# A change to a kernel

A Trainium2 kernel in raw Bass. Each change is traced through the code before it is run; then its result is given, and at the end why.

## The inputs

The reference program's inputs, by name, type and shape:

~~~text
x: float32 [16, 512, 128]
adj: float32 [512, 512]
L0_gnn_alpha_train: float32 [512]
L0_gnn_w: float32 [128, 128]
L0_gnn_d: float32 [128]
L0_gnn_fc_in_w: float32 [128, 128]
L0_gnn_fc_in_b: float32 [128]
L1_gnn_W1: float32 [128, 128]
L1_gnn_b1: float32 [128]
L1_gnn_W2: float32 [128, 128]
L1_gnn_b2: float32 [128]
~~~

## The kernel

This version passes the check below. Parts that the changes do not touch are left out, as marked.

~~~python
import math
import numpy as np
import concourse.bass as bass
from concourse import mybir
from contextlib import ExitStack
F32 = mybir.dt.float32
ALU = mybir.AluOpType
ACT = mybir.ActivationFunctionType
AX = mybir.AxisListType
P = 128
N = 512
T = N // P
# ... lines 13 to 19 left out
PACKED = [b for b in LEVELS if b < P]
# ... lines 21 to 25 left out
BIG = 1024.0
CHAIN = 8
PANEL = 16
SPARK = 1e-16
# ... lines 30 to 36 stand in the diff
INV = 7
def shape_constants():
    p = np.arange(P)
# ... lines 40 to 63 left out
class Chain:
    def __init__(self, eng, sem):
        self.eng, self.sem, self.n = eng, sem, 0
# ... lines 67 to 74 left out
    def mark(self, ins):
        self.post(ins)
        return self.n
    def wait(self, number):
        self.eng.wait_ge(self.sem, number)
# ... lines 80 to 86 left out
def wide(ap, n):
    return ap.unsqueeze(2).broadcast_to([ap.shape[0], ap.shape[1], n])
def eig_gnn(nc, x, adj, alpha, w, d, fcw, fcb, W1, b1, W2, b2, consts, out, stop=99):
    ctx = ExitStack()
    with ctx:
        def sb(name, shape):
            return ctx.enter_context(nc.sbuf_tensor(name, shape, F32))
        def sem(name):
# ... lines 95 to 101 stand in the diff
        base4 = sb("base4", [P, 3 * len(LEVELS) + 1, T])
        own = sb("own", [P, len(PACKED) + 1, P])
        sib = sb("sib", [P, INV, P])
        upper = sb("upper", [P, P])
        lower = sb("lower", [P, P])
        before = sb("before", [P, T, N])
# ... lines 108 to 122 left out
        wTd = sb("wTd", [P, D])
        fcwT = sb("fcwT", [P, D])
        cI = sb("cI", [P, P])
# ... lines 126 to 132 stand in the diff
        m3 = UR[:, T * N:2 * T * N].rearrange("p (t n) -> p t n", t=T)
        pairs = UR[:, :].rearrange("p (t n s) -> p t n s", t=T, s=2)
        flat = UR[:, :].rearrange("p (t m) -> p t m", t=T)
# ... lines 136 to 138 left out
        am = sb("am", [P, N + 8])
        qrow = sb("qrow", [P, N])
        small = sb("small", [P, 64])
        eye = big[:, 4608:5120].rearrange("p (a b) -> p a b", a=2)
        Vt = big[:, 2048:4096].rearrange("p (t n) -> p t n", t=T)
        lam = sb("lam", [P, T])
        junk = big[:, 4096:4608]
        cw = sb("cw", [P, 40])
# ... lines 147 to 158 left out
        degrees_ready = sem("degrees_ready")
        degree_roots_ready = sem("degree_roots_ready")
        inverse_roots_ready = sem("inverse_roots_ready")
# ... lines 162 to 175 stand in the diff
        rq_ready = sem("rq_ready")
        ucn_ready = sem("ucn_ready")
        bq_ready = sem("bq_ready")
# ... lines 179 to 196 left out
        panel_ready = sem("panel_ready")
        panel_copied = sem("panel_copied")
# ... lines 199 to 214 left out
        householder_chain = sem("householder_chain")
# ... lines 216 to 296 left out
        rows = [hT[:, i * 540:i * 540 + N + 2] for i in range(15)]
# ... lines 298 to 317 left out
        def back_unit(u):
            grp, m = u // T, u % T
            return grp, m, slice(grp * N, (grp + 1) * N)
# ... lines 321 to 336 left out
        def window(b, j):
            wl = max(b, P)
            w0 = j * P // wl * wl
            return slice(w0, w0 + wl)
        NOTE = small[:, 23:24]
        S0, RN, Q, RQ, HK, RB, SG, GT, GZ, INVB, NINVB, U1, TMP, P0, BETAQ, RB0, HAL = (small[:, i:i + 1] for i in range(17))
        NA, CY = small[:, 44:49], small[:, 50:52]
        XN, N2, AL = (NA[:, i:i + 1] for i in (2, 3, 4))
        corr, y, z, ucN, tcol, y0, acorr, yq = (c4[:, i, :] for i in range(8))
# ... lines 346 to 359 stand in the diff
            return slice((k + 1) // P, T)
        def window_of(k):
            tp = (k + 1) // P
            return tp, T - tp, (k + 1) % P
        def panels():
            for kb in range(PANEL, N - 1, PANEL):
                tp, n_on, pp = window_of(kb)
# ... lines 367 to 373 stand in the diff
                first_pair[k], current[k] = kb, (i + 1) % 2
        panel_at = {kb: (i, tp, n_on) for i, (kb, tp, n_on) in enumerate(panels())}
        narrow_from = next(k for k in range(N) if window_of(k)[1] == 1)
        last_wide = max(kb for kb in panel_at if panel_at[kb][2] > 1)
        ready_number, copied_number, rest_number = {}, {}, {}
        for kb, (index, t0, n0) in panel_at.items():
# ... lines 380 to 395 stand in the diff
            if kb in panel_at and k - kb < steps_of(panel_at[kb][2]):
                return (kb, k - kb) + panel_at[kb]
            return None
        def column_of(k, tiles, s):
            return pairs[:, tiles, k, s]
# ... lines 401 to 418 left out
        Mrow, AH = before, notafter
# ... lines 420 to 430 left out
        def _(sp):
# ... lines 432 to 448 left out
            sp.dma_start(own[:, :, :], consts["c_own"].rearrange("p (a b) -> p a b", a=len(PACKED) + 1)).then_inc(masks_loaded, 16)
# ... lines 450 to 453 left out
            for dst, name in ((before[:, :, :], "c_before"), (notafter[:, :, :], "c_notafter")):
# ... lines 455 to 458 left out
            for u in range(GROUPS * T):
                grp, m, cols = back_unit(u)
                sp.wait_ge(result_ready, 4 * (u + 1))
                sp.dma_start(out[4 * grp:4 * grp + 4, m * P:(m + 1) * P, :].rearrange("b p d -> p b d"),
                             xs[:, m, cols].rearrange("p (b d) -> p b d", b=4)).then_inc(result_written, 16)
            sp.wait_ge(result_written, 16 * GROUPS * T)
        @block.tensor
        def _(pe):
# ... lines 467 to 486 left out
            def euler():
                n = 0
                tile = lambda m: slice(m * P, (m + 1) * P)
# ... lines 490 to 539 left out
                for at, mat, width, since in ((1, Mt, 1, 0), (2, M2t, 1, 0), (3, M3t, 3, 0), (6, M3t, 3, 3)):
                    pe.wait_ge(euler_stored, n)
                    for m in range(T):
                        for j in range(T):
                            last = nc.tensor.matmul(ps[6 + n % 2][:, m * width:(m + 1) * width], mat[:, j, tile(m)],
                                                    ones_chain[:, j, since:since + width], start=(j == 0), stop=(j == T - 1))
# ... lines 546 to 568 left out
                for grp in range(4):
                    cols = slice(grp * N, (grp + 1) * N)
# ... lines 571 to 592 left out
                    for third in (2, 1, 0):
                        for m in range(T):
                            pe.wait_ge(euler_stored, n if m == 0 else n - 1)
                            if third < 2:
                                for j in range(T):
                                    nc.tensor.matmul(ps[6 + n % 2][:, :], M3t[:, j, tile(m)], h[:, j, cols] if third else middle[:, j, :],
                                                     start=(j == 0), stop=False)
                                    yield
                            if third == 0:
                                nc.tensor.matmul(ps[6 + n % 2][:, :].rearrange("p (b d) -> p b d", b=4), ident[:, 0:P],
                                                 offset_field[:, m:m + 1, :].broadcast_to([P, 4, D]), start=False, stop=False)
                            for i in range(4):
                                for r in range(STEP3):
                                    last = nc.tensor.matmul(ps[6 + n % 2][:, tile(i)], Zt[r][i][:, tile(m)], terms[STEP3 * third + r],
                                                            start=(third == 2 and r == 0), stop=(r == STEP3 - 1 and (third == 2 or i == 3)))
# ... lines 608 to 612 left out
            def reflected_product(k):
                tp, n_on, pp = window_of(k)
# ... lines 615 to 617 left out
                else:
                    pe.wait_ge(zq_ready, k + 1)
                    nc.tensor.matmul(ps[4][:, 64:66], z[:, 0:1].broadcast_to([P, P]), flat[:, tp, 2 * k:2 * k + 4:3],
                                     start=True, stop=True).then_inc(s_ready, 1)
            def keep_clock(halves):
                for _ in range(halves):
                    nc.tensor.matmul(ps[1][:, 0:2 * P].rearrange("p (a d) -> p a d", a=2), ident[:, 0:P],
                                     ident[:, 0:P].unsqueeze(1).broadcast_to([P, 2, P]), start=True, stop=True)
            state = euler()
            adds_done = 0
            for k in range(N - 1):
                tp, n_on, pp = window_of(k)
                first, npend = first_pair[k], k - first_pair[k]
                final = k == N - 2
                x_of = lambda j: pairs[:, j, k, 1:2]
                one = ident[:, pp:pp + 1]
                over = lambda col: col.broadcast_to([P, P])
                switched = k and current[k] != current[k - 1]
                def pivot_row():
                    if npend:
                        pe.wait_ge(r_ready, k)
                        nc.tensor.matmul(ps[4][:, 0:2 * npend], over(one), flat[:, tp, 2 * first:2 * k],
# ... lines 640 to 649 stand in the diff
                pe.wait_ge(x_ready, k + 1)
                if k and k <= narrow_from:
                    pe.wait_ge(zq_ready, k)
                if k:
                    pe.wait_ge(u_ready, k)
                for j in range(tp, T):
                    last = nc.tensor.matmul(ps[2][:, 0:2 * npend + 3], over(x_of(j)), flat[:, j, 2 * first:2 * k + 3],
                                            start=(j == tp), stop=(j == T - 1))
                last.then_inc(dots_ready, 1)
# ... lines 659 to 670 stand in the diff
                    tile_product(T - 1).then_inc(products_ready, 1)
                else:
# ... lines 673 to 679 stand in the diff
                        nc.tensor.matmul(ps[3][:, 0:1], narrow_mats[current[k]], x_of(tp),
                                         start=True, stop=True).then_inc(y0_ready, 1)
                    pivot_row()
                for _ in range(euler_units(k)[1]):
                    next(state, None)
                keep_clock(halves_of[k][1])
                stage = panel_stage(k)
# ... lines 687 to 693 stand in the diff
                        pe.wait_ge(r_ready, k)
                        if copied_before[kb]:
                            pe.wait_ge(panel_copied, copied_before[kb])
                        for j in range(t0, T):
                            last = nc.tensor.transpose(ps[5][0:2 * PANEL, j * P:(j + 1) * P],
                                                       flat[:, j, 2 * (kb - PANEL):2 * kb], ident[:, 0:P])
                        last.then_inc(panel_ready, 1)
                    if step == 1:
                        pe.wait_ge(panel_copied, copied_number[kb, "rows", 0])
                        nc.tensor.matmul(ps[5][0:2 * PANEL, cols], swap[:, :], panel_rows[0][:, cols],
                                         start=True, stop=True).then_inc(panel_ready, 1)
                    if n0 > 1:
                        if 0 <= step - 2 < n0:
# ... lines 707 to 718 stand in the diff
                                         start=True, stop=True).then_inc(panel_ready, 1)
                        adds_done += 1
                if final:
# ... lines 722 to 725 left out
                else:
                    pe.wait_ge(y_done, k + 1)
                    nc.tensor.matmul(ps[3][:, 8:10], over(y[:, 0:1]), flat[:, tp, 2 * k + 1:2 * k + 3],
# ... lines 729 to 750 left out
            def reflector_products():
                one = ident[:, 0:P]
                pe.wait_ge(triangles_ready, 2 * T)
                for s in range(INV):
# ... lines 755 to 757 left out
                    for grp in range(T):
                        o = slice(grp * P, (grp + 1) * P)
# ... lines 760 to 764 left out
                    for grp in range(T):
                        o = slice(grp * P, (grp + 1) * P)
# ... lines 767 to 774 left out
                for grp in range(T):
                    mine = slice(grp * P, (grp + 1) * P)
# ... lines 777 to 795 left out
            def coupling_rows(li):
                b = LEVELS[li]
                pe.wait_ge(couplings_z_ready, li + 1)
                if b < P:
                    nw = T * b
                    nc.tensor.matmul(ps[0][:, 0:nw], own[:, li, :], own_rhs[:, 0:nw], start=True, stop=True)
                    nc.tensor.matmul(ps[1][:, 0:nw], own[:, li, :], own_rhs[:, nw:2 * nw],
# ... lines 803 to 807 left out
            for li, b in enumerate(LEVELS):
# ... lines 809 to 813 left out
                if packed:
                    for i, bank in enumerate((ps[0], ps[2], ps[3])):
                        pe.wait_ge(permutation_ready, 3 * li + i + 1)
                        nc.tensor.matmul(bank[:, 0:nw], own[:, li, :], own_rhs[:, i * nw:(i + 1) * nw],
# ... lines 818 to 867 left out
                if not final:
                    pe.wait_ge(basis_t_stored, li + 1)
                    if packed:
                        last = nc.tensor.matmul(ps[2][:, 0:nw], own[:, li, :], coupled_basis[:, 0:nw], start=True, stop=True)
                    else:
                        for w0, wl, js in windows(b):
                            win = slice(w0, w0 + wl)
# ... lines 875 to 896 left out
                for w0, wl, js in windows(b):
                    win = slice(w0, w0 + wl)
                    for j in js:
                        for i in js:
                            lhs, rhs = (m3, A) if final else (A, m3)
# ... lines 902 to 906 left out
            def back(u):
                grp, m, cols = back_unit(u)
# ... lines 909 to 912 left out
                for j in range(T):
                    last = nc.tensor.matmul(ps[6 + u % 2][:, :], A[:, j, m * P:(m + 1) * P], h[:, j, cols],
# ... lines 915 to 952 left out
        def _(pool):
            z = Chain(pool, pool_chain)
            z.post(nc.gpsimd.memset(UR[:, :], 0.0))
# ... lines 956 to 964 left out
                units = nc.gpsimd.tensor_copy(pairs[:, t, t * P:(t + 1) * P, 0], ident[:, 0:P])
            units.then_inc(pairs_zeroed, 1)
            ts(cI[:, :], ident[:, 0:P], (1.0 - DT) / DT, None, ALU.mult)
# ... lines 968 to 974 stand in the diff
                ts(dcol[:, :], dcol[:, :], 0.0, 1.0, ALU.max, ALU.min).then_inc(constants_ready, 1)
                pool.wait_ge(gate_ready, 1)
                yield
                for j in range(T):
                    mine = slice(j * P, (j + 1) * P)
# ... lines 980 to 996 left out
            for k in range(N - 1):
                pool.wait_ge(root_ready, 2 * k + 2)
                z(ts(SG, AL, 0.0, 0.5, ALU.is_ge, ALU.subtract))
                tt(HAL, AL, SG, ALU.mult).then_inc(signs_ready, 1)
                z(ts(GZ, XN, 0.0, 0.5, ALU.is_le, ALU.subtract))
                tt(P0, GZ, SG, ALU.mult).then_inc(signs_ready, 1)
                ts(GT, XN, 0.0, None, ALU.is_gt).then_inc(signs_ready, 1)
                if k < N - 2:
                    pool.wait_ge(beta_ready, k + 1)
                    pool.wait_ge(signs_ready, 3 * k + 3)
                    z(tt(U1, AL, erow[:, k:k + 1], ALU.subtract))
# ... lines 1008 to 1013 left out
                if k % PANEL == PANEL - 1:
# ... lines 1015 to 1018 left out
            four = lambda m: m.unsqueeze(1).broadcast_to([P, T, P])
# ... lines 1020 to 1038 left out
        def _(act):
# ... lines 1040 to 1072 left out
            def euler():
                n = 0
                tile = lambda m: slice(m * P, (m + 1) * P)
# ... lines 1076 to 1112 left out
                for at, width in ((1, 1), (2, 1), (3, 3), (6, 3)):
# ... lines 1114 to 1116 left out
                    nc.scalar.activation(ones_chain[:, :, at:at + width], ps[6 + n % 2][:, 0:T * width].rearrange("p (t v) -> p t v", t=T),
# ... lines 1118 to 1132 left out
                for grp in range(4):
                    cols = slice(grp * N, (grp + 1) * N)
# ... lines 1135 to 1142 left out
                    for third in (2, 1, 0):
                        for m in range(T):
                            for _ in range(3 if third == 2 else 7):
                                yield
                            act.wait_ge(euler_ready, n + 1)
                            nc.scalar.activation(middle[:, m, :] if third == 1 else h[:, m, cols], ps[6 + n % 2][:, :],
# ... lines 1149 to 1151 left out
            def pair_mask(k):
                tp, n_on, pp = window_of(k)
                if pp < P - 1:
                    nc.scalar.activation(pair_masks[:, tp, :], lower[:, pp:pp + 2][:, ::-1], ACT.Copy).then_inc(masks_ready, 1)
                else:
                    nc.scalar.activation(pair_masks[:, tp + 1, 0:1], lower[:, 0:1], ACT.Copy).then_inc(masks_ready, 1)
            def panel_copy(k, what):
                stage = panel_stage(k)
# ... lines 1160 to 1207 stand in the diff
                if npend:
# ... lines 1209 to 1215 stand in the diff
                    nc.scalar.activation(pairs[:, tp, N - 1, 0:1], ident[:, 0:1], ACT.Copy, scale=0.0).then_inc(unit_cleared, 1)
                if k and window_of(k - 1)[0] != tp:
                    nc.scalar.activation(pairs[:, tp - 1, k, 0:1], ident[:, 0:1], ACT.Copy, scale=0.0)
                if not final:
# ... lines 1220 to 1223 left out
                        nc.scalar.activation(yq[:, 0:1], y[:, 0:1], ACT.Copy, scale=RQ).then_inc(yq_ready, 1)
                    if n_on > 1:
                        special = 0 if after else 1
# ... lines 1227 to 1236 stand in the diff
                        if special + 1 < n_on:
                            more = n_on - special - 1
                            nc.scalar.activation(tcol2[:, special + 1:n_on, :], y[:, special + 1:n_on].unsqueeze(2).broadcast_to([P, more, 2]),
# ... lines 1240 to 1248 left out
                    nc.scalar.activation(pairs[:, tp, k, 0:1], ident[:, pp:pp + 1], ACT.Identity, scale=U1,
                                         bias=pairs[:, tp, k, 0:1]).then_inc(u_ready, 1)
# ... lines 1251 to 1300 left out
            for j in range(T):
                nc.scalar.activation(Vt[:, j, :].rearrange("p (a b) -> p a b", a=T),
                                     ones[:, :].unsqueeze(1).broadcast_to([P, T, P]), ACT.Copy, scale=0.0).then_inc(vt_zeroed, 1)
# ... lines 1304 to 1309 left out
            for li, b in enumerate(LEVELS):
                act.wait_ge(z_squares_ready, li + 1)
                used = slice(1, min(T * b, N) + 1)
                nc.scalar.activation(rows[9][:, used], rows[4][:, used], ACT.Sqrt).then_inc(z_roots_ready, 1)
# ... lines 1314 to 1337 left out
                for i in range(T):
                    win = window(b, i)
                    last = nc.scalar.activation(A[:, i, win], ps[4 + i][:, win], ACT.Copy)
# ... lines 1341 to 1348 left out
            def unit_squares(u):
                grp, m, cols = back_unit(u)
                act.wait_ge(means_ready, u + 1)
                for i in range(4):
                    mine = slice(m * C + grp * N + i * D, m * C + grp * N + (i + 1) * D)
# ... lines 1354 to 1358 left out
            for n in range(B + 2):
# ... lines 1360 to 1364 left out
                if 2 <= n < 2 + T:
                    i = n - 2
                    act.wait_ge(vectors_transposed, i + 1)
                    nc.scalar.activation(A[:, i, :], ps[6 + i % 2][:, :], ACT.Copy).then_inc(vectors_t_stored, 1)
# ... lines 1369 to 1377 left out
        def _(dve):
# ... lines 1379 to 1390 left out
            c(tt(dgv, rs, dg, ALU.subtract))
# ... lines 1392 to 1404 left out
            c.post(ts(dd, pos, 1.0, None, ALU.subtract))
            half = c4[:, 12, :]
            c(ts(half, dis, -0.5, None, ALU.mult))
            for m in range(T):
                dve.wait_ge(adj_transposed, m + 1)
                c.post(tt(whole[:, m, :], ps[1 + m][:, :], m1[:, m, :], ALU.add))
            c.sync()
            dve.wait_ge(inverse_roots_row_ready, 1)
            for j in range(T):
                c.post(stt(out=whole[:, j, :], in0=whole[:, j, :], scalar=half[:, j:j + 1],
                           in1=ps[0][:, :], op0=ALU.mult, op1=ALU.mult))
            c.sync()
            for j in range(T):
                stt(out=whole[:, j, j * P:(j + 1) * P], in0=ident[:, 0:P],
                    scalar=dd[:, j:j + 1], in1=whole[:, j, j * P:(j + 1) * P],
                    op0=ALU.mult, op1=ALU.add).then_inc(rest_ready, 1)
# ... lines 1421 to 1423 left out
            dve.wait_ge(rest_ready, T)
            h_.post(nc.vector.tensor_copy(small[:, 40:41], whole[:, 0, 0:1]))
            h_.post(nc.vector.tensor_copy(pairs[:, 1:T, 0, :], whole[:, 1:T, 0:1].broadcast_to([P, T - 1, 2])))
            h_.post(tt(pairs[:, 0, 0, 0:1], whole[:, 0, 0:1], lower[:, 1:2], ALU.mult))
            h_.post(stt(out=pairs[:, 0, 0, 1:2], in0=whole[:, 0, 0:1], scalar=lower[:, 0:1], in1=sparks[:, 1, 1:2],
# ... lines 1429 to 1446 stand in the diff
                return h_.mark(stt(out=space[:, 0:2 * npend].rearrange("p (l s) -> p l s", s=2),
                                   in0=pairs[:, T - 1, first:first + npend, :], scalar=1.0, in1=swapped,
                                   op0=ALU.mult, op1=ALU.mult, accum_out=out[:, 0:1]))
            def next_column(k):
                first, npend = first_pair[k], k - first_pair[k]
                dve.wait_ge(pivot_row_ready, k)
                h_.wait(narrow_sum(acorr, first, npend, ps[4], am[:, 216:432]))
                at = k + 1 - (T - 1) * P
                return tt(AH[:, T - 1:T, k], narrow_mats[current[k]][:, at:at + 1], acorr[:, 0:1], ALU.add)
            def next_reflected(k):
                tp, n_on, pp = window_of(k)
                on, here = slice(tp, T), slice(0, n_on)
                dve.wait_ge(yq_ready, k + 1)
                dve.wait_ge(bq_ready, k + 1)
                stt(out=z[:, 0:1] if n_on == 1 else column_of(k, on, 1), in0=AH[:, on, k], scalar=BETAQ, in1=yq[:, here],
                    op0=ALU.mult, op1=ALU.subtract).then_inc(zq_ready, 1)
            def reflected_dot(k):
                tp, n_on, pp = window_of(k)
                on = slice(tp, T)
                if n_on > 1:
                    dve.wait_ge(zq_ready, k + 1)
                    dve.wait_ge(u_ready, k + 1)
                    stt(out=am[:, 508:508 + n_on], in0=column_of(k, on, 1), scalar=1.0, in1=column_of(k, on, 0),
                        op0=ALU.mult, op1=ALU.mult, accum_out=SPART).then_inc(z_ready, 1)
            state = {"added": 0}
            def half_dot(k):
                dve.wait_ge(s_ready, k)
                return h_.mark(ts(HK, ps[4][:, 64:65], RQ, -0.5, ALU.mult, ALU.mult))
            def inverse_root(k):
                dve.wait_ge(root_ready, 2 * k + 1)
                return h_.mark(nc.vector.reciprocal(RB0, S0))
            def reflected_pair(k, npend, has_hk):
                tb, nb, _ = window_of(k - 1)
                h_.wait(has_hk)
                has_fix = h_.mark(stt(out=ps[2][:, 2 * npend - 1:2 * npend], in0=NA[:, 0:1], scalar=HK,
                                      in1=NA[:, 1:2] if nb > 1 else ps[4][:, 65:66], op0=ALU.mult, op1=ALU.add))
                stt(out=column_of(k - 1, slice(tb, T), 1), in0=column_of(k - 1, slice(tb, T), 0), scalar=HK,
                    in1=column_of(k - 1, slice(tb, T), 1) if nb > 1 else z[:, 0:1],
                    op0=ALU.mult, op1=ALU.add).then_inc(r_ready, 1)
                return has_fix
            def panel_rests(k):
                stage = panel_stage(k)
# ... lines 1489 to 1501 stand in the diff
                first, npend = first_pair[k], k - first_pair[k]
# ... lines 1503 to 1513 stand in the diff
                if k:
                    has_hk = half_dot(k)
                dve.wait_ge(root_ready, 2 * k + 2)
                if k:
                    has_fix = reflected_pair(k, npend, has_hk)
                h_.wait(inverse)
                has_rn = h_.mark(stt(out=RN, in0=N2, scalar=RB0, in1=S0, op0=ALU.mult, op1=ALU.add))
                if npend:
                    dve.wait_ge(r_ready, k)
                    h_.wait(has_fix)
                    has_products = products(on, n_on, first, npend, ps[2], am[:, 0:216])
                h_.wait(has_rn)
                has_rb = h_.mark(nc.vector.reciprocal(RB, RN))
                dve.wait_ge(signs_ready, 3 * k + 1)
                has_q = h_.mark(stt(out=Q, in0=RN, scalar=HAL, in1=N2, op0=ALU.mult, op1=ALU.add))
                h_.wait(has_rb)
                dve.wait_ge(signs_ready, 3 * k + 2)
                stt(out=INVB, in0=P0, scalar=8.0, in1=RB, op0=ALU.mult, op1=ALU.mult).then_inc(invb_ready, 1)
                if npend:
                    dve.wait_ge(pivot_row_ready, k)
                    has_column = products(on, n_on, first, npend, ps[4], am[:, 216:432])
                    h_.wait(has_products)
                panel_rests(k)
                dve.wait_ge(product_parts_ready, k + 1)
                summed(y[:, here], n_on, npend, am[:, 0:216]).then_inc(y_done, 1)
# ... lines 1539 to 1541 left out
                stt(out=am[:, 504:504 + n_on], in0=y[:, here], scalar=1.0, in1=x_now,
                    op0=ALU.mult, op1=ALU.mult, accum_out=CY[:, 0:1]).then_inc(y_ready, 1)
                h_.wait(has_q)
                nc.vector.reciprocal(RQ, Q).then_inc(rq_ready, 1)
                has_ninvb = h_.mark(stt(out=NINVB, in0=P0, scalar=-8.0, in1=RB, op0=ALU.mult, op1=ALU.mult))
# ... lines 1547 to 1549 left out
                stt(out=uc2[:, here, :], in0=pairs[:, on, k, 1:2].broadcast_to([P, n_on, 2]), scalar=RQ, in1=pair_masks[:, on, :],
                    op0=ALU.mult, op1=ALU.mult).then_inc(ucn_ready, 1)
                dve.wait_ge(column_parts_ready, k + 1)
                if npend:
                    h_.wait(has_column)
                h_.post(summed(AH[:, on, k], n_on, npend, am[:, 216:432]))
                dve.wait_ge(cy_ready, k + 1)
                h_.wait(has_ninvb)
                has_tmp = h_.mark(stt(out=TMP, in0=NINVB, scalar=ps[3][:, 8:9], in1=ps[3][:, 9:10], op0=ALU.mult, op1=ALU.add))
                h_.wait(has_tmp)
# ... lines 1560 to 1562 left out
                off = on_next.start - tp
                stt(out=pairs[:, on_next, k + 1, :], in0=uc2[:, off:n_on, :], scalar=TMP, in1=tcol2[:, off:n_on, :],
                    op0=ALU.mult, op1=ALU.add).then_inc(x_ready, 1)
            def narrow_column(k):
                tp, n_on, pp = window_of(k)
                first, npend = first_pair[k], k - first_pair[k]
                final = k == N - 2
                x_now = column_of(k, slice(tp, T), 1)
# ... lines 1571 to 1576 left out
                if stage and stage[1] == 3:
                    kb, step, index, t0, n0 = stage
                    dve.wait_ge(panel_ready, ready_number[kb, 2])
                    tt(narrow_mats[(index + 1) % 2], narrow_mats[index % 2], ps[5][:, (T - 1) * P:N], ALU.add).then_inc(panel_added, 1)
                    state["added"] += 1
                if current[k] != current[k - 1]:
# ... lines 1583 to 1586 left out
                has_fix = reflected_pair(k, npend, has_hk)
                h_.wait(inverse)
                has_rn = h_.mark(stt(out=RN, in0=N2, scalar=RB0, in1=S0, op0=ALU.mult, op1=ALU.add))
                if not final:
                    dve.wait_ge(r_ready, k)
                    h_.wait(has_fix)
                    has_corr = narrow_sum(corr, first, npend, ps[2], am[:, 0:216])
                h_.wait(has_rn)
                has_rb = h_.mark(nc.vector.reciprocal(RB, RN))
                dve.wait_ge(signs_ready, 3 * k + 1)
                has_q = h_.mark(stt(out=Q, in0=RN, scalar=HAL, in1=N2, op0=ALU.mult, op1=ALU.add))
                if not final:
                    h_.wait(has_corr)
# ... lines 1600 to 1602 left out
                h_.wait(has_rb)
                has_ninvb = h_.mark(stt(out=NINVB, in0=P0, scalar=-8.0, in1=RB, op0=ALU.mult, op1=ALU.mult))
# ... lines 1605 to 1607 left out
                h_.wait(has_q)
                nc.vector.reciprocal(RQ, Q).then_inc(rq_ready, 1)
                masks = lower[:, pp:pp + 2][:, ::-1]
                h_.wait(has_ninvb)
                has_mb = h_.mark(tt(MBS, masks, NINVB.broadcast_to([P, 2]), ALU.mult))
                dve.wait_ge(rq_ready, k + 1)
                dve.wait_ge(x_ready, k + 1)
                stt(out=ucN[:, 0:2], in0=x_now[:, 0:1].broadcast_to([P, 2]), scalar=RQ, in1=masks,
                    op0=ALU.mult, op1=ALU.mult).then_inc(ucn_ready, 1)
                h_.wait(has_mb)
# ... lines 1618 to 1621 left out
                h_.wait(has_ninvb)
                has_tmp = h_.mark(stt(out=TMP, in0=NINVB, scalar=ps[3][:, 8:9], in1=ps[3][:, 9:10], op0=ALU.mult, op1=ALU.add))
                h_.wait(has_tmp)
                dve.wait_ge(ucn_ready, k + 1)
                stt(out=pairs[:, tp, k + 1, :], in0=ucN[:, 0:2], scalar=TMP, in1=tcol[:, 0:2],
                    op0=ALU.mult, op1=ALU.subtract).then_inc(x_ready, 1)
# ... lines 1628 to 1653 left out
            for j in range(T):
                first = max(j * P, 1)
# ... lines 1656 to 1664 left out
            h_.wait(has_products)
# ... lines 1666 to 1673 left out
            h_.wait(has_diagonals)
# ... lines 1675 to 1777 left out
            for li, b in enumerate(LEVELS):
# ... lines 1779 to 2016 left out
                def secular(at, left, right_gap, keep_bounds):
# ... lines 2018 to 2034 left out
                    g.wait(has_sum1)
# ... lines 2036 to 2042 left out
                    g.wait(has_ends)
# ... lines 2044 to 2047 left out
                    g.wait(has_sum2)
# ... lines 2049 to 2055 left out
                    g.wait(has_left)
                    g.post(tt(H, to_left, bb, ALU.mult))
                    has_distances = g.mark(tt(x2, bb, x2, ALU.subtract))
                    g.wait(has_side)
# ... lines 2060 to 2062 left out
                    g.wait(has_distances)
# ... lines 2064 to 2067 left out
                    g.wait(has_sum3)
                    g.post(tt(sum3, H, sum3, ALU.mult))
                    g.wait(has_products)
# ... lines 2071 to 2168 left out
            def back_sums(u):
                grp, m, cols = back_unit(u)
# ... lines 2171 to 2182 left out
            def unit_result(u):
                grp, m, cols = back_unit(u)
# ... lines 2185 to 2197 left out
            for n in range(B + 2):
# ... lines 2199 to 2203 left out
                if 1 <= n <= B:
                    dve.wait_ge(mlp_ready, n)
                    tt(h[:, :, (n - 1) * D:n * D], ps[4 + (n + 1) % 2][:, :].rearrange("p (m d) -> p m d", m=T),
                       b2_r[:, :].unsqueeze(1).broadcast_to([P, T, D]), ALU.add).then_inc(mlp_stored, 1)
# ... lines 2208 to 2235 left out
~~~

## The check

Each version is built for the chip and then run in the instruction-level simulator with its race detector on. The run must end, and the outputs must be finite and agree with the reference within bounds. A version can fail by a data race, a semaphore race, a deadlock, NaN or inf, wrong values, a read of memory that it has not written, or a refusal by the build. The simulator fills memory that was never written with NaN and refuses most reads of bytes that still belong to an earlier tile.

## Change 1, to the kernel above

~~~diff
--- before.py
+++ after.py
@@ -30,7 +30,7 @@
 STEP3 = 3
 EULER_GROUPS = 127
 EULER_UNITS = 551
-PARTS = 3
+PARTS = 1
 NORMS_AT_ONCE = 2
 NEWTON = 5
 SAFE = 2.0 ** -12
@@ -95,7 +95,7 @@
             return ctx.enter_context(nc.semaphore(name))
         ps = [ctx.enter_context(nc.psum_tensor(f"ps{i}", [P, N], F32)) for i in range(8)]
         ident = sb("ident", [P, P + 1])
-        big = sb("big", [P, 2 * PARTS * T * N // 2])
+        big = sb("big", [P, 6144])
         iota = big[:, 5632:6144]
         G = sb("G", [P, STEPS, P])
         leafsel = big[:, 5120:5632]
@@ -126,7 +126,7 @@
         sparks = sb("sparks", [P, P, 2])
         swap = sb("swap", [2 * PANEL, 2 * PANEL])
         A = big[:, 0:2048].rearrange("p (t n) -> p t n", t=T)
-        whole = big[:, 3072:5120].rearrange("p (t n) -> p t n", t=T)
+        whole = A
         AsT = sb("AsT", [P, T, N])
         UR = sb("UR", [P, 2 * T * N])
         U = UR[:, 0:T * N].rearrange("p (t n) -> p t n", t=T)
@@ -162,14 +162,11 @@
         inverse_roots_row_ready = sem("inverse_roots_row_ready")
         pairs_zeroed = sem("pairs_zeroed")
         x_ready = sem("x_ready")
-        split_ready = sem("split_ready")
-        x_copied = sem("x_copied")
         column_parts_ready = sem("column_parts_ready")
         products_ready = sem("products_ready")
         product_parts_ready = sem("product_parts_ready")
         masks_ready = sem("masks_ready")
         rest_ready = sem("rest_ready")
-        part_stored = sem("part_stored")
         panel_rest = sem("panel_rest")
         root_ready = sem("root_ready")
         r_ready = sem("r_ready")
@@ -346,14 +343,8 @@
         MB, SPART, MBS = small[:, 32:33], small[:, 33:34], small[:, 34:36]
         scratch = [junk[:, :], eye[:, :, :].rearrange("p a b -> p (a b)"), leafsel[:, :], iota[:, :]]
         panel_rows = [junk_a[0:2 * PANEL, :], qrow[0:2 * PANEL, :]]
-        in_halves = big[:, :].bitcast(BF16).rearrange("p (b q t n) -> p b q t n", b=2, q=PARTS, t=T)
-        parts = [in_halves[:, i] for i in range(2)]
-        narrow_mats = [own[:, i, :] for i in range(2)]
-        own16 = own[:, 2, :].bitcast(BF16)
-        ident16 = own16[:, 0:P]
-        pairs16 = UR[:, :].bitcast(BF16).rearrange("p (t n s h) -> p t n s h", t=T, s=2, h=2)
-        xsp = cw[:, 0:12].rearrange("p (t c) -> p t c", c=3)
-        xsp16 = cw[:, 0:12].bitcast(BF16).rearrange("p (t c h) -> p t c h", c=3, h=2)
+        parts = [big[:, 2048 * i:2048 * (i + 1)].rearrange("p (t n) -> p t n", t=T) for i in range(2)]
+        narrow_mats = [m[:, T - 1, (T - 1) * P:N] for m in parts]
         pair_masks, uc2, tcol2 = (cw[:, 12 + 8 * i:20 + 8 * i].rearrange("p (t s) -> p t s", s=2) for i in range(3))
         banks = [ps[0], ps[1], ps[5]]
         def tiles_on(k):
@@ -367,7 +358,7 @@
                 if kb + steps_of(n_on) < N - 1:
                     yield kb, tp, n_on
         def steps_of(n_on):
-            return 5 + n_on if n_on > 1 else 4
+            return 3 + n_on if n_on > 1 else 4
         first_pair, current = [0] * N, [0] * N
         for i, (kb, tp, n_on) in enumerate(panels()):
             for k in range(kb + steps_of(n_on), N):
@@ -380,16 +371,10 @@
             for step in range(steps_of(n0)):
                 if step < 2 or step - 2 < n0:
                     ready_number[kb, step] = len(ready_number) + 1
-                if n0 > 1 and 0 <= step - 5 < n0:
-                    copied_number[kb, "second", step - 5] = len(copied_number) + 1
                 if step in (1, 2):
                     copied_number[kb, "rows", step - 1] = len(copied_number) + 1
                 if n0 > 1 and 0 <= step - 3 < n0:
-                    copied_number[kb, "first", step - 3] = len(copied_number) + 1
-                if n0 > 1 and 0 <= step - 5 < n0:
-                    rest_number[kb, "third", step - 5] = len(rest_number) + 1
-                if n0 > 1 and 0 <= step - 4 < n0:
-                    rest_number[kb, "second", step - 4] = len(rest_number) + 1
+                    rest_number[kb, step - 3] = len(rest_number) + 1
         copied_before = {kb: copied_number[kb, "rows", 0] - 1 for kb in panel_at}
         def panel_stage(k):
             kb = k - k % PANEL
@@ -640,10 +625,8 @@
                                          start=True, stop=True).then_inc(pivot_row_ready, 1)
                 def tile_product(m):
                     for j in range(tp, T):
-                        for q in range(PARTS):
-                            last = nc.tensor.matmul(ps[3][:, 16 + 3 * m:19 + 3 * m], parts[current[k]][:, q, j, m * P:(m + 1) * P],
-                                                    xsp16[:, j, :, 1], start=(j == tp and q == 0),
-                                                    stop=(j == T - 1 and q == PARTS - 1))
+                        last = nc.tensor.matmul(ps[3][:, 16 + m:17 + m], parts[current[k]][:, j, m * P:(m + 1) * P],
+                                                x_of(j), start=(j == tp), stop=(j == T - 1))
                     return last
                 if k == narrow_from:
                     reflected_product(k - 1)
@@ -659,12 +642,8 @@
                 if n_on > 1:
                     if k:
                         reflected_product(k - 1)
-                    pe.wait_ge(split_ready, k + 1)
-                    pe.wait_ge(x_copied, k + 1)
-                    if k == 0:
-                        pe.wait_ge(part_stored, PARTS * T)
                     if switched:
-                        pe.wait_ge(panel_rest, rest_number[first, "third", panel_at[first][2] - 1])
+                        pe.wait_ge(panel_rest, rest_number[first, panel_at[first][2] - 1])
                     for m in range(tp, T - 1):
                         tile_product(m)
                     pivot_row()
@@ -673,7 +652,7 @@
                     if k > narrow_from:
                         reflected_product(k - 1)
                     else:
-                        pe.wait_ge(panel_copied, copied_number[last_wide, "first", panel_at[last_wide][2] - 1])
+                        pe.wait_ge(panel_rest, rest_number[last_wide, panel_at[last_wide][2] - 1])
                     if not final:
                         if switched:
                             pe.wait_ge(panel_added, adds_done)
@@ -687,7 +666,6 @@
                 if stage:
                     kb, step, index, t0, n0 = stage
                     cols = slice(t0 * P, N)
-                    old, new = parts[index % 2], parts[(index + 1) % 2]
                     if step == 0:
                         if adds_done:
                             pe.wait_ge(panel_added, adds_done)
@@ -707,12 +685,9 @@
                             i = step - 2
                             pe.wait_ge(panel_copied, copied_number[kb, "rows", 1])
                             if i > 2:
-                                pe.wait_ge(panel_rest, rest_number[kb, "third", i - 3])
-                            for q in range(PARTS):
-                                nc.tensor.matmul(banks[i % 3][:, cols], ident16, old[:, q, t0 + i, cols],
-                                                 start=(q == 0), stop=False)
+                                pe.wait_ge(panel_rest, rest_number[kb, i - 3])
                             nc.tensor.matmul(banks[i % 3][:, cols], panel_rows[0][:, (t0 + i) * P:(t0 + i + 1) * P],
-                                             panel_rows[1][:, cols], start=False, stop=True).then_inc(panel_ready, 1)
+                                             panel_rows[1][:, cols], start=True, stop=True).then_inc(panel_ready, 1)
                     elif step == 2:
                         pe.wait_ge(panel_copied, copied_number[kb, "rows", 1])
                         nc.tensor.matmul(ps[5][:, cols], panel_rows[0][:, cols], panel_rows[1][:, cols],
@@ -968,7 +943,6 @@
             nc.gpsimd.tensor_copy(swap[:, :].rearrange("p (l s) -> p l s", s=2),
                                   ident[0:2 * PANEL, 0:2 * PANEL].rearrange("p (l s) -> p l s", s=2)[:, :, ::-1])
             nc.gpsimd.memset(cw[:, 12:20], 1.0)
-            nc.gpsimd.tensor_copy(ident16, ident[:, 0:P])
             ts(sparks[:, :, 1], ident[:, 0:P], SPARK, None, ALU.mult).then_inc(constants_ready, 1)
             def preparations():
                 pool.wait_ge(weights_loaded, 16 * 8)
@@ -1160,48 +1134,31 @@
                 if not stage:
                     return
                 kb, step, index, t0, n0 = stage
-                i = {"rows": step - 1, "first": step - 3, "second": step - 5}[what]
+                i = step - 1
                 if (kb, what, i) not in copied_number:
                     return
-                cols, new = slice(t0 * P, N), parts[(index + 1) % 2]
-                if what == "rows":
-                    act.wait_ge(panel_ready, ready_number[kb, i])
-                    nc.scalar.activation(panel_rows[i][:, cols], ps[5][0:2 * PANEL, cols], ACT.Copy).then_inc(panel_copied, 1)
-                    return
-                if what == "first":
-                    act.wait_ge(panel_ready, ready_number[kb, i + 2])
-                    if kb == last_wide and i == n0 - 1:
-                        nc.scalar.activation(narrow_mats[(index + 1) % 2], banks[i % 3][:, (T - 1) * P:N], ACT.Copy)
-                else:
-                    act.wait_ge(panel_rest, rest_number[kb, what, i])
-                nc.scalar.activation(new[:, 0 if what == "first" else 1, t0 + i, cols], banks[i % 3][:, cols],
-                                     ACT.Copy).then_inc(panel_copied, 1)
+                cols = slice(t0 * P, N)
+                act.wait_ge(panel_ready, ready_number[kb, i])
+                nc.scalar.activation(panel_rows[i][:, cols], ps[5][0:2 * PANEL, cols], ACT.Copy).then_inc(panel_copied, 1)
             state = euler()
             act.wait_ge(tables_loaded, 16 * 2)
             act.wait_ge(constants_ready, 1)
             pair_mask(0)
-            for q in range(PARTS):
-                for j in range(T):
-                    act.wait_ge(rest_ready, q * T + j + 1)
-                    nc.scalar.activation(parts[0][:, q, j, :], whole[:, j, :], ACT.Copy).then_inc(part_stored, 1)
-            act.wait_ge(part_stored, PARTS * T)
+            act.wait_ge(rest_ready, T)
             for k in range(N - 1):
                 tp, n_on, pp = window_of(k)
                 on, here = slice(tp, T), slice(0, n_on)
                 first, npend = first_pair[k], k - first_pair[k]
                 final = k == N - 2
-                width = 2 * npend + 3
-                if n_on > 1:
-                    act.wait_ge(x_ready, k + 1)
-                    nc.scalar.activation(xsp[:, on, 0], column_of(k, on, 1), ACT.Copy).then_inc(x_copied, 1)
+                width = 2 * npend + 1
                 for _ in range(euler_units(k - 1)[2] if k else 0):
                     next(state, None)
                 panel_copy(k, "rows")
                 if n_on > 1:
                     if k and current[k] != current[k - 1]:
-                        act.wait_ge(panel_rest, rest_number[first, "third", panel_at[first][2] - 1])
+                        act.wait_ge(panel_rest, rest_number[first, panel_at[first][2] - 1])
                     nc.scalar.activation(am[:, 216:216 + n_on * width].rearrange("p (t l) -> p t l", t=n_on)[:, :, 2 * npend:width],
-                                         parts[current[k]][:, :, on, k + 1].rearrange("p q t -> p t q"),
+                                         parts[current[k]][:, on, k + 1:k + 2],
                                          ACT.Copy).then_inc(column_parts_ready, 1)
                 act.wait_ge(dots_ready, k + 1)
                 nc.scalar.activation(S0, ps[2][:, 2 * npend + 1:2 * npend + 2], ACT.Sqrt).then_inc(root_ready, 1)
@@ -1209,7 +1166,6 @@
                     nc.scalar.activation(NA, ps[2][:, 2 * npend - 2:2 * npend + 3], ACT.Copy).then_inc(root_ready, 1)
                 else:
                     nc.scalar.activation(NA[:, 2:5], ps[2][:, 0:3], ACT.Copy).then_inc(root_ready, 1)
-                panel_copy(k, "second")
                 if norms_at(k, 0):
                     next(norms)
                 if final:
@@ -1227,10 +1183,9 @@
                         act.wait_ge(invb_ready, k + 1)
                         act.wait_ge(masks_ready, k + 1)
                         nc.scalar.activation(MBS, pair_masks[:, tp + special, :], ACT.Copy, scale=INVB).then_inc(mb_ready, 1)
-                        panel_copy(k, "first")
                         act.wait_ge(products_ready, k + 1)
                         nc.scalar.activation(am[:, 0:n_on * width].rearrange("p (t l) -> p t l", t=n_on)[:, :, 2 * npend:width],
-                                             ps[3][:, 16 + 3 * tp:16 + 3 * T].rearrange("p (t q) -> p t q", q=3),
+                                             ps[3][:, 16 + tp:16 + T].unsqueeze(2),
                                              ACT.Copy).then_inc(product_parts_ready, 1)
                         act.wait_ge(y_done, k + 1)
                         act.wait_ge(mb_ready, k + 1)
@@ -1429,18 +1384,14 @@
                         op0=ALU.mult, op1=ALU.add))
             h_.sync()
             nc.vector.memset(NOTE, 0.0).then_inc(x_ready, 1)
-            for q in range(PARTS - 1):
-                for j in range(T):
-                    dve.wait_ge(part_stored, q * T + j + 1)
-                    tt(whole[:, j, :], whole[:, j, :], parts[0][:, q, j, :], ALU.subtract).then_inc(rest_ready, 1)
             def products(tiles, n_on, first, npend, bank, space):
-                width = 2 * npend + 3
+                width = 2 * npend + 1
                 swapped = bank[:, 0:2 * npend].rearrange("p (l s) -> p l s", s=2)[:, :, ::-1]
                 mine = space[:, 0:n_on * width].rearrange("p (t l) -> p t l", t=n_on)
                 return h_.mark(tt(mine[:, :, 0:2 * npend].rearrange("p t (l s) -> p t l s", s=2), pairs[:, tiles, first:first + npend, :],
                                   swapped.unsqueeze(1).broadcast_to([P, n_on, npend, 2]), ALU.mult))
             def summed(out, n_on, npend, space):
-                width = 2 * npend + 3
+                width = 2 * npend + 1
                 return nc.vector.tensor_reduce(out, space[:, 0:n_on * width].rearrange("p (t l) -> p t l", t=n_on), AX.X, ALU.add)
             def narrow_sum(out, first, npend, bank, space):
                 swapped = bank[:, 0:2 * npend].rearrange("p (l s) -> p l s", s=2)[:, :, ::-1]
@@ -1489,13 +1440,11 @@
                 if not stage:
                     return
                 kb, step, index, t0, n0 = stage
-                cols, new = slice(t0 * P, N), parts[(index + 1) % 2]
-                for what, i in (("third", step - 5), ("second", step - 4)):
-                    if (kb, what, i) in rest_number:
-                        before = "first" if what == "second" else "second"
-                        dve.wait_ge(panel_copied, copied_number[kb, before, i])
-                        tt(banks[i % 3][:, cols] if what == "second" else new[:, 2, t0 + i, cols], banks[i % 3][:, cols],
-                           new[:, 0 if what == "second" else 1, t0 + i, cols], ALU.subtract).then_inc(panel_rest, 1)
+                cols, i = slice(t0 * P, N), step - 3
+                if (kb, i) in rest_number:
+                    dve.wait_ge(panel_ready, ready_number[kb, i + 2])
+                    tt(parts[(index + 1) % 2][:, t0 + i, cols], parts[index % 2][:, t0 + i, cols], banks[i % 3][:, cols],
+                       ALU.add).then_inc(panel_rest, 1)
             def wide_column(k):
                 tp, n_on, pp = window_of(k)
                 on, here = slice(tp, T), slice(0, n_on)
@@ -1503,11 +1452,8 @@
                 x_now = column_of(k, on, 1)
                 beta = erow[:, k:k + 1]
                 dve.wait_ge(x_ready, k + 1)
-                has_rest = h_.mark(tt(xsp[:, on, 1], x_now, pairs16[:, on, k, 1, 1], ALU.subtract))
                 if k:
                     next_reflected(k - 1)
-                h_.wait(has_rest)
-                tt(xsp[:, on, 2], xsp[:, on, 1], xsp16[:, on, 1, 1], ALU.subtract).then_inc(split_ready, 1)
                 if k:
                     reflected_dot(k - 1)
                 inverse = inverse_root(k)
~~~

### Trace

1. The hunks, in order.
- `PARTS` goes from 3 to 1.
- `big` becomes a literal 6144 columns.
- `whole` moves from big[3072:5120] to `A` (big[0:2048]).
- Semaphores `split_ready`, `x_copied` and `part_stored` go.
- `parts` becomes two fp32 [P,4,512] views (big[0:2048], big[2048:4096]). `narrow_mats` become their last diagonal blocks. `ident16`, `pairs16`, `xsp` and `xsp16` go.
- `steps_of` becomes 3 + n_on, and the panel numbering keeps only rows and one rest per tile.
- `tile_product` becomes one fp32 matmul per j into ps[3] column 16+m.
- PE waits change to `panel_rest` with the new keys. The panel bank takes only the rank-32 product.
- Pool loses the `ident16` copy.
- ACT loses the split copies and `act.wait_ge(x_ready, k + 1)`. Its `am` copies are one column wide.
- DVE loses the rest subtractions and the x split. `panel_rests` becomes old + bank into new.

2. Size of `big`: 2·3·4·512//2 = 6144, so the total is unchanged. junk, eye, leafsel and iota lie at 4096 and up, outside both parts. No space question arises.

3. Who writes parts[0] before its first read? It is `whole`, written by the four `stt` that each end `.then_inc(rest_ready, 1)`. ACT waits `act.wait_ge(rest_ready, T)`. PE lost its `part_stored` wait, but DVE passes `dve.wait_ge(rest_ready, T)` before `memset(NOTE...).then_inc(x_ready, 1)`, and PE waits `x_ready` ≥ 1 at k = 0. The PE read is therefore ordered. Other early users of big[0:2048] are not printed.

4. Is the new matmul legal? `parts[...][:, j, m*P:(m+1)*P]` is an fp32 [128,128] stationary operand, and `x_of(j)` is an fp32 [128,1] moving operand in SBUF. The output is one fp32 column in ps[3]. For k = 0, m = 0..3 gives columns 16..19. Each group closes before the next opens, so a later `start=True` clears bits but no finished data, as the Trainium skill's PSUM page states. ACT reads `ps[3][:, 16 + tp:16 + T].unsqueeze(2)`, shape [P,n_on,1], matching one `am` column. The shapes close.

5. Can x be overwritten while PE reads it? `next_reflected(k)` rewrites column k, s = 1, in the next trip. DVE has by then passed `dve.wait_ge(product_parts_ready, k + 1)`, which follows `products_ready` from the last tile product. This closes.

6. Panel at kb = 16, n0 = 4: the steps are 0..6. PE issues i = 0..3 at steps 2..5 into ps[0], ps[1], ps[5], ps[0]. DVE adds i at steps 3..6, waiting `ready_number[kb, i + 2]`. At i = 3 PE waits `rest_number[kb, 0]`, which DVE posts at step 3, two trips earlier. There is no cycle. At k = 23 the matrix switches, and both PE and ACT wait for `rest_number[16, 3]`. The next transpose into ps[5] follows that PE wait, so the DVE read of ps[5] is complete. The last wide panel, kb = 368 with n0 = 2, ends at step 4 (k = 372), before `narrow_from` = 383.

7. Does narrow code read finished bytes? PE at k = 383 waits the last `panel_rest` of `last_wide`. DVE's `next_column` waits `pivot_row_ready`, issued after it. This closes. Vt now shares bytes with narrow_mats[1]. ACT clears Vt only after its loop, and the intervening lines 1251 to 1300 are left out, so nothing is concluded there.

8. The removed `act.wait_ge(x_ready, k + 1)` stood in front of the `xsp` copy and, further down, the write of `am[:, 216:216 + n_on * width]`. The copy went, but the write remains. Which wait now keeps it behind DVE's previous read of that area? In `wide_column(k)` the read is `h_.post(summed(AH[:, on, k], n_on, npend, am[:, 216:432]))`, after `ucn_ready` and before the `stt` that posts `x_ready`.

At k = 0, npend = 0 and width = 1, so DVE reads am[216:220]. At k = 1, npend = 1 and width = 3, so ACT writes columns 218, 221, 224 and 227. Column 218 is common. At k = 10 (npend 10, width 21) DVE reads 216..299. At k = 11 (width 23) ACT writes 238, 261, 284 and 307, three of them inside the read range. At the last wide trips the stride differs but the ranges still overlap.

9. Which other orders exist? At the head of ACT trip k, the printed lines before the write are the Euler steps, `panel_copy(k, "rows")` (only at panel steps 1 and 2, waiting on PE's earlier transposes), and the switch wait. At k = 1 the panel copy returns and no switch occurs. The next wait, `dots_ready` ≥ 2, would imply `x_ready` but comes after the write. In ACT's trip k-1 the printed waits include `products_ready`, `y_done` and `mb_ready`. DVE posts `y_done` before the column sum, so it does not cover it. `column_parts_ready` runs the other way, from ACT to DVE. Semaphores are the only link between engines; neither queue holds the other.

10. Lines 1240 to 1248 and 1251 onward are left out. A wait there on DVE's later progress could close the gap. The visible data there do not require it: U1 comes from Pool using AL and `erow`, while a mask rewrite would need only `ucn_ready`, posted just before the sum. So no printed edge orders ACT's write after DVE's read. The product area am[0:216] remains safe, because ACT waits `products_ready`, which follows PE's `x_ready` wait.

11. Other places, briefly. Removing the Pool copy leaves `constants_ready` on the following `ts`. Removed `panel_copied` counts have no printed waiter under old keys. fp32 products do not weaken accuracy against the three-part split. `keep_clock` writes ps[1], and its panel schedule is left out.

12. Ranking: the write-after-read on am[216:432], first possible between DVE trip 0 and ACT trip 1, is the earliest fault shown. It is a missing order, and its certainty is limited only by the unseen ACT lines. No deadlock, shape or unwritten-read fault was found. The forecast is a data race on `am`, with a pass possible if an omitted ACT wait covers the column sum.

Verdict before the run: it fails with a data race (chance of passing: 45 in 100).

### Result

The version failed with a data race.

~~~text
RaceCondition: Single-core race (core 0)
WRITE(am) without proper synchronization with prior op READ(am) which is DVE instruction #49, but this WRITE is only synchronized with DVE instructions through #48.
Prior Instruction I-30474 : DVE TensorReduce wait:S[column_parts_ready]>=1 out=[dt.float32@notafter_set:[[2048, 128], [512, 4]]] in=[dt.float32@am_set+216:[[520, 128], [1, 4], [1, 1]]] op=AluOpType.add axis=AxisListType.X  update:S[householder_chain]++1
Current Instruction I-20358 : ACT Activation out=[dt.float32@am_set+218:[[520, 128], [3, 4]]] in=[dt.float32@big_set+2:[[6144, 128], [512, 4]], 0, 1, 0] func=ActivationFunctionType.Copy  update:S[column_parts_ready]++1
~~~

## Trying a fix

Steps 8 and 9 found this fault. ACT I-20358, trip k = 1, writes from am+218 step 3; DVE TensorReduce #49 (I-30474), trip 0, reads am[216:220], while ACT is ordered only through DVE #48. The removed `x_ready` wait must return ahead of that write.

~~~diff
--- before.py
+++ after.py
@@ -1152,4 +1152,6 @@
                 final = k == N - 2
                 width = 2 * npend + 1
+                if n_on > 1:
+                    act.wait_ge(x_ready, k + 1)
                 for _ in range(euler_units(k - 1)[2] if k else 0):
                     next(state, None)
~~~

The update that brings `x_ready` to k + 1 ends DVE trip k-1, after the column sum and the `has_tmp` wait that covers its chain post, so ACT's write follows the read. DVE needs nothing from ACT trip k to post it, so no cycle appears. The remaining risk is a second fault hidden by the first: `keep_clock` in `ps[1]` with shorter panels, or early and late sharing of `big` in unprinted lines. A pass is more likely. Chance of passing: 81 in 100.

The patched version passed the check.

The pass confirms that the restored wait closes the reported race and that no second fault stops this check; the patched version was not run on a chip. The patch cures the fault and gives back one deleted wait with its `if n_on > 1:`, while the rest of the change stands. At the head of the trip it also holds back the Euler steps and the row copy, an overlap that a wait directly before the `am` write, under the later `if n_on > 1:`, would keep (not run).

## Why change 1 failed

The rule that decides is in the Trainium skill's architecture overview: engines run independently, and unsynced concurrent access to the same memory is a real hazard. Before the change, `act.wait_ge(x_ready, k + 1)`, placed for the `xsp` copy, also held the column copy behind the last sum. DVE posts that count after `h_.wait(has_tmp)`, and `has_tmp` is marked on the chain after the sum's post. A run on the chip could go wrong too: an early write would replace the trip 0 value in column 218 (not run).

The trace in hindsight. The deciding step was 8, which asked what else the removed wait had guarded and computed the common column; step 9 found no other printed edge. Both hold. Two details elsewhere are loose: step 3 credits all of `whole` to the four last `stt`, which rewrite only its diagonal blocks after earlier `stt` wrote the full rows, and step 9 speaks of transposes where the row copy at panel step 2 waits on the `swap` matmul. Step 10 left open that a wait in the left-out ACT lines closes the gap; the result settles that nothing there covers the sum. Step 3 (other early users of big[0:2048]), step 7 (the clearing of Vt after the loop) and step 11 (the `keep_clock` schedule) also met left-out lines. The patched version passed with only the wait restored, so none of them failed this check.

To carry over. When a copy is deleted together with the semaphore wait in front of it, list every later read and write on that engine that the wait also held back, and check that some other order, direct or through a third engine, still covers the other engines' conflicting accesses to those bytes.
